# A change to a kernel

A Trainium2 kernel in raw Bass. Each change is traced through the code before it is run; then its result is given, and at the end why.

## The inputs

From the reference program:

~~~python
kernel_name = 'mk_macaron_d1_jaxref_r8_b28879'
_drawn_inputs = setup_inputs
def setup_inputs(seed: int=0):
    np.random.seed(seed)
    _w = jnp.asarray
    def _L0_attn_setup():
        import jax, jax.numpy as jnp
        import numpy as np
        D_MODEL = 256
        D_HEAD = 128
        N_HEADS = 16
        D_LATENT = 64
        B = 2
        S = 256
        key = jax.random.key(seed)
        ks = jax.random.split(key, 6)
        sc = 0.02
        return {'x': jax.random.normal(ks[0], (B, S, D_MODEL), jnp.float32), 'W_down': jax.random.normal(ks[1], (D_LATENT, D_MODEL), jnp.float32) * sc, 'W_uk': jax.random.normal(ks[2], (N_HEADS * D_HEAD, D_LATENT), jnp.float32) * sc, 'W_uv': jax.random.normal(ks[3], (N_HEADS * D_HEAD, D_LATENT), jnp.float32) * sc, 'W_q': jax.random.normal(ks[4], (N_HEADS * D_HEAD, D_MODEL), jnp.float32) * sc, 'W_o': jax.random.normal(ks[5], (D_MODEL, N_HEADS * D_HEAD), jnp.float32) * sc}
    _L0_attn_in = _L0_attn_setup()
    def _L0_ffn_setup():
        import jax, jax.numpy as jnp
        import numpy as np
        import math
        NUM_EXPERTS = 12
        TOP_K = 2
        CAP_FACTOR = 1.25
        key = jax.random.key(seed)
        k0, k1, k2, k3, k4 = jax.random.split(key, 5)
        B, S, H, F = (4, 512, 256, 32)
        hidden_states = jax.random.normal(k0, (B, S, H), jnp.float32)
        gate_w = jax.random.normal(k1, (NUM_EXPERTS, H), jnp.float32) * 0.02
        w1 = jax.random.normal(k2, (NUM_EXPERTS, F, H), jnp.float32) * 0.02
        w2 = jax.random.normal(k3, (NUM_EXPERTS, H, F), jnp.float32) * 0.02
        w3 = jax.random.normal(k4, (NUM_EXPERTS, F, H), jnp.float32) * 0.02
        return dict(hidden_states=hidden_states, gate_w=gate_w, w1=w1, w2=w2, w3=w3)
    _L0_ffn_in = _L0_ffn_setup()
    _d = {'L0_attn_x': _L0_attn_in['x'], 'L0_attn_W_down': _L0_attn_in['W_down'], 'L0_attn_W_uk': _L0_attn_in['W_uk'], 'L0_attn_W_uv': _L0_attn_in['W_uv'], 'L0_attn_W_q': _L0_attn_in['W_q'], 'L0_attn_W_o': _L0_attn_in['W_o'], 'L0_ffn_gate_w': _L0_ffn_in['gate_w'], 'L0_ffn_w1': _L0_ffn_in['w1'], 'L0_ffn_w2': _L0_ffn_in['w2'], 'L0_ffn_w3': _L0_ffn_in['w3']}
    _x0 = _d['L0_attn_x']
    _d['L0_attn_x'] = jax.random.normal(jax.random.fold_in(jax.random.key(seed), 1), (2, 512, 256), dtype=_x0.dtype)
    del _x0
    return _d
def setup_inputs(seed=0):
    import zlib
    import numpy as np
    out = dict(_drawn_inputs(seed))
    spreads = {}
    factors = {'L0_attn_W_down': 7.206,
     'L0_attn_W_uk': 8.0,
     'L0_attn_W_uv': 6.324,
     'L0_attn_W_q': 8.0,
     'L0_attn_W_o': 6.436,
     'L0_ffn_gate_w': 8.0,
     'L0_ffn_w1': 8.0,
     'L0_ffn_w2': 8.0,
     'L0_ffn_w3': 8.0}
    for name, (base, spread) in spreads.items():
        noise = np.random.default_rng([zlib.crc32(name.encode()), seed]).standard_normal(out[name].shape)
        drawn = base * np.exp(spread * noise) if base else spread * noise
        out[name] = jnp.asarray(drawn.astype(out[name].dtype))
    for name, factor in factors.items():
        out[name] = (out[name] * factor).astype(out[name].dtype)
    return out
~~~

## The kernel

This version passes the check below. Parts that the changes do not touch are left out, as marked.

~~~python
import concourse.bass as bass
from concourse import mybir
from contextlib import ExitStack
def bass_macaron_moe_mla_moe(
    nc: bass.Bass,
    x_in: bass.AP,
    W_down: bass.AP,
    W_uk: bass.AP,
    W_uv: bass.AP,
    W_q: bass.AP,
    W_o: bass.AP,
    gate_w: bass.AP,
    w1: bass.AP,
    w2: bass.AP,
    w3: bass.AP,
    out: bass.AP,
):
    F32 = mybir.dt.float32
    BF16 = mybir.dt.bfloat16
    FP16 = mybir.dt.float16
    I32 = mybir.dt.int32
    ALU = mybir.AluOpType
    ACT = mybir.ActivationFunctionType
    AX = mybir.AxisListType
    P = 128
    B, SEQ, D = x_in.shape
    T = B * SEQ
    NB = T // P
    SB = SEQ // P
    DC = D // P
    HALF = T // 2
    HB = HALF // P
    E, F, _ = w1.shape
    EF = E * F
    FC = EF // P
    EPC = P // F
    CAP = -(-T * 5 // (E * 4))
    LAT = W_down.shape[0]
    H = W_uk.shape[0] // P
    NP = H // 2
    SCALE = 1.0 / float(P) ** 0.5
    EPS = 1e-5
    HUGE = 1.5e38
    HEAD_UNITS = [[(0, 2, 0), (0, 0, 3 * P)], [(0, 3, 0)], [(0, 1, 0), (1, 1, 2 * P)],
                  [(1, 2, 0), (1, 0, 3 * P)], [(1, 3, 0)]]
    HU = len(HEAD_UNITS)
    UNITS = 2 * HU
    SEQ_DONE = {2: 0, 4: 1}
    SCORE_BANK = [0, 1, 2, 0, 1, 2, 0, 1, 2, 1]
    HELD_BY = [-4, -1, -2, 0, 1, 2, 3, 4, 5, 7]
    x_d = x_in.rearrange("b s d -> (b s) d").rearrange("(n p) d -> p n d", p=P)
    out_d = out.rearrange("b s d -> (b s) d").rearrange("(n p) d -> p n d", p=P)
    ctx = ExitStack()
    with ctx:
        def sb(name, shape, dt):
            return ctx.enter_context(nc.sbuf_tensor(name, shape, dt))
        def sem(name):
            return ctx.enter_context(nc.semaphore(name))
# ... lines 59 to 61 left out
        onesb = sb("onesb", [P, P], BF16)
# ... lines 63 to 66 left out
        X = sb("X", [P, NB, D], F32)
        xn = sb("xn", [P, NB, D], F32)
        xT = sb("xT", [P, DC, T], F32)
        xT_hi = sb("xT_hi", [P, DC, T], FP16)
# ... lines 71 to 99 left out
        w3n = sb("w3n", [P, FC, D], F32)
# ... lines 101 to 103 left out
        gateT = sb("gateT", [P, DC, E], F32)
# ... lines 105 to 127 left out
        nmax = sb("nmax", [P, UNITS, 2], F32)
        rsum = sb("rsum", [P, B, SB], F32)
        cst = sb("cst", [P, B, SB, LAT], F32)
        bank = [ctx.enter_context(nc.psum_tensor(f"bank{i}", [P, 512], F32)) for i in range(8)]
        ld = {n: sem(f"ld_{n}") for n in ("x0", "x1", "gate", "w1", "w3", "w2", "wd", "wq", "wuk", "wuv", "wo")}
        consts = sem("consts")
        const_step = sem("const_step")
        var_ready = [sem(f"var_ready{i}") for i in range(3)]
        std_ready = [sem(f"std_ready{i}") for i in range(3)]
        xn_ready = [sem(f"xn_ready{i}") for i in range(3)]
        xT_ps = [sem(f"xT_ps{i}") for i in range(3)]
        xT_32 = [sem(f"xT_32_{i}") for i in range(2)]
        xThi_ready = [sem(f"xThi_ready{i}") for i in range(3)]
        xTlo_ready = [sem(f"xTlo_ready{i}") for i in range(3)]
        lg_ps = [sem(f"lg_ps{i}") for i in range(2)]
# ... lines 143 to 150 left out
        z_ready = [sem(f"z_ready{i}") for i in range(2)]
# ... lines 152 to 156 left out
        hTlo_dve = [sem(f"hTlo_dve{i}") for i in range(2)]
        y_ps = [sem(f"y_ps{i}") for i in range(2)]
        x_added = [sem(f"x_added{i}") for i in range(3)]
        w_ps = sem("w_ps")
        w_hi = sem("w_hi")
        w_lo = sem("w_lo")
        m_ps = sem("m_ps")
        m_hi = sem("m_hi")
        m_lo = sem("m_lo")
        woT_ps = sem("woT_ps")
        woT_ready = sem("woT_ready")
        n_ps = sem("n_ps")
        n_hi = sem("n_hi")
# ... lines 170 to 197 left out
        def weight_splits():
            for n, wT in enumerate((w1T, w3T)):
                for c in range(DC):
                    yield bank[2 * n + c][:, 0:EF], [t[:, c, :] for t in wT]
            yield bank[4][:, 0:2 * D], [t[:, 0:2, :].rearrange("p j d -> p (j d)") for t in w2T]
            yield bank[5][:, 0:D], [t[:, 2, :] for t in w2T]
            src = bank[5][:, D:D + DC * LAT].rearrange("p (c l) -> p c l", c=DC)
            yield src.unsqueeze(2).to_broadcast([P, DC, 2, LAT]), [t[:, :, :, :] for t in wdT]
        N_W = 2 * DC + 3
        GATE_AT = D + DC * LAT
        def tokens(t):
            return slice(t * HALF, (t + 1) * HALF)
        def blk(n):
            return slice(n * P, (n + 1) * P)
        def beyond(i, j):
            return isinstance(i, int) and i * UNITS + j >= NP * UNITS
        @block.sync
        def _(sp):
            sp.dma_start(X[:, 0:HB, :], x_d[:, 0:HB, :]).then_inc(ld["x0"], 16)
            sp.dma_start(X[:, HB:NB, :], x_d[:, HB:NB, :]).then_inc(ld["x1"], 16)
            sp.dma_start(gaten[:, :], gate_w).then_inc(ld["gate"], 16)
            for c in range(DC):
                sp.dma_start(w2n[:, c, :].rearrange("p (e f) -> p e f", e=E),
                             w2[:, blk(c), :].rearrange("e p f -> p e f")).then_inc(ld["w2"], 16)
            sp.dma_start(wdn[:, :], W_down).then_inc(ld["wd"], 16)
            sp.dma_start(wq, W_q.rearrange("(h p) d -> p h d", p=P)).then_inc(ld["wq"], 16)
            sp.dma_start(wuk[:, :, :], W_uk.rearrange("(h p) l -> p h l", p=P)).then_inc(ld["wuk"], 16)
            sp.dma_start(wo, W_o.rearrange("(c p) n -> p c n", p=P)).then_inc(ld["wo"], 16)
            sp.dma_start(wuv[:, :, :], W_uv.rearrange("(h p) l -> p h l", p=P)).then_inc(ld["wuv"], 16)
            sp.wait_ge(woT_ready, 8)
            with sp.Fori(0, NP) as i:
                for t in range(2):
                    sp.wait_ge(u_lo, i * 2 + (t + 1))
                    for side in range(2):
                        for part in range(2):
                            sp.dma_start(uc[LAT * part:LAT * (part + 1), bass.ds(i * 2 + side, 1), tokens(t)],
                                         stage[LAT * side:LAT * (side + 1), 0, part:part + 1, tokens(t)]).then_inc(u_moved[t], 16)
            for n in range(NB):
                sp.wait_ge(x_added[2], n + 1)
                sp.dma_start(out_d[:, n, :], X[:, n, :]).then_inc(stored, 16)
            sp.wait_ge(stored, 16 * NB)
        @block.gpsimd
        def _(pool):
            nc.gpsimd.memset(ident[:, :], 0.0)
            nc.gpsimd.memset(tri[:, :], 1.0)
            nc.gpsimd.memset(onesb[:, :], 1.0)
            nc.gpsimd.memset(maskneg[:, :], 0.0)
            nc.gpsimd.memset(sel[:, :, :], 0.0)
            nc.gpsimd.memset(lat[:, :, LAT:LAT + 1], 1.0)
            nc.gpsimd.iota(rank_i[:, :, :], pattern=[[0, NB], [-1, E]], base=E, channel_multiplier=0).then_inc(const_step, 1)
            pool.wait_ge(const_step, 1)
            nc.gpsimd.affine_select(out=ident[:, :], in_=ident[:, :], compare_op=ALU.not_equal, fill=1.0,
                                    base=0, pattern=[[-1, P]], channel_multiplier=1)
            nc.gpsimd.affine_select(out=tri[:, :], in_=tri[:, :], compare_op=ALU.is_ge, fill=0.0,
                                    base=0, pattern=[[1, P]], channel_multiplier=-1)
            nc.gpsimd.affine_select(out=maskneg[:, :], in_=maskneg[:, :], compare_op=ALU.is_ge, fill=-1e30,
                                    base=0, pattern=[[-1, P]], channel_multiplier=1)
            nc.gpsimd.tensor_copy(rank[:, :, :], rank_i[:, :, :])
            nc.gpsimd.affine_select(out=sel[:, :, :], in_=sel[:, :, :], compare_op=ALU.not_equal, fill=1.0,
                                    base=0, pattern=[[EPC, FC], [1, EPC], [0, F]], channel_multiplier=-1).then_inc(const_step, 1)
            pool.wait_ge(const_step, 2)
            nc.gpsimd.tensor_copy(identb[:, :], ident[:, :])
            nc.gpsimd.affine_select(out=sel[:, :, :], in_=sel[:, :, :], compare_op=ALU.not_equal, fill=1.0,
                                    base=E, pattern=[[EPC, FC], [1, EPC], [0, F]], channel_multiplier=-1).then_inc(consts, 1)
            def ffn(L):
                k = 0
                for t in range(2):
                    for c in range(DC):
                        k += 1
                        pool.wait_ge(xThi_ready[2 * L], k)
                        nc.gpsimd.tensor_tensor(xT_lo[:, c, tokens(t)], xT[:, c, tokens(t)], xT_hi[:, c, tokens(t)],
                                                ALU.subtract).then_inc(xTlo_ready[2 * L], 1)
                for s in range(0, 2 * FC, 2):
                    t, j = divmod(s, FC)
                    pool.wait_ge(hThi_ready[L], s + 1)
                    nc.gpsimd.tensor_tensor(hT_lo[:, j, tokens(t)], g[:, j, tokens(t)], hT_hi[:, j, tokens(t)],
                                            ALU.subtract).then_inc(hTlo_pool[L], 1)
            ffn(0)
            pool.wait_ge(n_hi, 4)
            with pool.Fori(0, H - 1) as h:
                for b in range(B):
                    pool.wait_ge(ctx_free, h * B + (B + b + 1))
                    nc.gpsimd.tensor_copy(c_hi[:, SB * b:SB * (b + 1), bass.ts(h, LAT)], cst[:, b, :, :]).then_inc(chi_ready, 1)
                    pool.wait_ge(chi_ready, h * B + (b + 1))
                    nc.gpsimd.tensor_tensor(c_lo[:, SB * b:SB * (b + 1), bass.ts(h, LAT)], cst[:, b, :, :],
                                            c_hi[:, SB * b:SB * (b + 1), bass.ts(h, LAT)], ALU.subtract).then_inc(clo_ready, 1)
            ffn(1)
        @block.scalar
        def _(act):
            act.dma_start(w1n[:, :, :], w1.rearrange("e f d -> (e f) d").rearrange("(j p) d -> p j d", p=P)).then_inc(ld["w1"], 16)
            act.dma_start(w3n[:, :, :], w3.rearrange("e f d -> (e f) d").rearrange("(j p) d -> p j d", p=P)).then_inc(ld["w3"], 16)
            def layernorm_std(i, t):
                act.wait_ge(var_ready[i], t + 1)
                half = slice(t * HB, (t + 1) * HB)
                nc.scalar.activation(std[:, half], ve[:, half], ACT.Sqrt).then_inc(std_ready[i], 1)
            def split_xT(L, t):
                for c in range(DC):
                    act.wait_ge(xT_32[L], DC * t + c + 1)
                    nc.scalar.copy(xT_hi[:, c, tokens(t)], xT[:, c, tokens(t)]).then_inc(xThi_ready[2 * L], 1)
            def ffn(L):
                def copy_h1(s):
                    act.wait_ge(h_ps[L], s + 1)
                    if s >= 2:
                        act.wait_ge(z_ready[L], s - 1)
                    nc.scalar.copy(h1c[:, s % 2, :], bank[2 * (s % 2)][:, :]).then_inc(h1_ready[L], 1)
                def silu(s):
                    t, j = divmod(s, FC)
                    act.wait_ge(z_ready[L], s + 1)
                    nc.scalar.activation(g[:, j, tokens(t)], g[:, j, tokens(t)], ACT.Silu).then_inc(silu_ready[L], 1)
                def split_h(s):
                    t, j = divmod(s, FC)
                    act.wait_ge(hw_ready[L], s + 1)
                    nc.scalar.copy(hT_hi[:, j, tokens(t)], g[:, j, tokens(t)]).then_inc(hThi_ready[L], 1)
                copy_h1(0)
                copy_h1(1)
                split_xT(L, 1)
                silu(0)
                silu(1)
                act.wait_ge(dlt_ready[L], 1)
                nc.scalar.activation(e2[:, :], dlt[:, :], ACT.Exp).then_inc(e2_ready[L], 1)
                for s in range(2, 2 * FC - 1):
                    copy_h1(s)
                    if s > 2:
                        silu(s - 1)
                split_h(0)
                copy_h1(5)
                silu(4)
                split_h(1)
                silu(5)
                for s in range(2, 2 * FC):
                    split_h(s)
            layernorm_std(0, 0)
            for k, (src, dst) in enumerate(weight_splits()):
                act.wait_ge(w_ps, N_W if k >= N_W - 2 else k + 1)
                nc.scalar.copy(dst[0], src).then_inc(w_hi, 1)
                if k == 2 * DC - 1:
                    split_xT(0, 0)
                    layernorm_std(0, 1)
            ffn(0)
            for k in range(4):
                act.wait_ge(m_ps, k + 1)
                c, hg = divmod(k, 2)
                nc.scalar.activation(Mq[0][:, c, 8 * hg:8 * hg + 8, :].rearrange("p h l -> p (h l)"), bank[4 + k][:, :],
                                     ACT.Copy, scale=SCALE).then_inc(m_hi, 1)
            layernorm_std(1, 0)
            layernorm_std(1, 1)
            for k in range(8):
                act.wait_ge(woT_ps, k + 1)
                nc.scalar.copy(woT[:, 2 * k:2 * k + 2, :].rearrange("p h d -> p (h d)"), bank[k % 4][:, :]).then_inc(woT_ready, 1)
            for k in range(2 * DC):
                t, c = divmod(k, DC)
                act.wait_ge(xT_ps[1], k + 1)
                nc.scalar.copy(xT_hi[:, c, tokens(t)], bank[k][:, :]).then_inc(xThi_ready[1], 1)
            def split_queries(i, t):
                if not isinstance(i, int):
                    act.wait_ge(u_moved[t], i * 64)
                act.wait_ge(u_ps, i * 2 + (t + 1))
                nc.scalar.copy(stage[:, 0, 0, tokens(t)], bank[7][:, :]).then_inc(u_hi, 1)
            def exponent(i, j):
                u = j % UNITS
                act.wait_ge(max_ready, i * UNITS + (j + 1))
                for n, (b, q, at) in enumerate(HEAD_UNITS[u % HU]):
                    cols = slice(at, at + P * (q + 1))
                    last = nc.scalar.activation(prob[:, u % 2, cols], bank[SCORE_BANK[u]][:, cols], ACT.Exp,
                                                bias=nmax[:, u, n:n + 1])
                last.then_inc(prob_ready, 1)
            def split(i, j):
                act.wait_ge(pT_ps, i * UNITS + (j + 1))
                nc.scalar.copy(pT_hi[:, j % 2, :], bank[3 + j % 2][:, :]).then_inc(pThi_ready, 1)
            def attention_step(i, j, queries=True):
                if not beyond(i, j + 3):
                    exponent(i, j + 3)
                if queries and j in (1, 3):
                    split_queries(i + 1, j // 2)
                if not beyond(i, j + 2):
                    split(i, j + 2)
            split_queries(0, 0)
            for t in range(2):
                act.wait_ge(lat_ps, t + 1)
                nc.scalar.copy(latT_hi[:, tokens(t)], bank[4 + t][:, :]).then_inc(lat_hi, 1)
            act.wait_ge(lat_ps, 3)
            nc.scalar.copy(lat[:, :, 0:LAT], bank[6][:, :].rearrange("p (n l) -> p n l", n=NB)).then_inc(lat_hi, 1)
            split_queries(0, 1)
            for k in range(4):
                act.wait_ge(n_ps, k + 1)
                nc.scalar.copy(Nv[0][:, 2 * k:2 * k + 2, :].rearrange("p h d -> p (h d)"), bank[k][:, :]).then_inc(n_hi, 1)
            exponent(0, 0)
            exponent(0, 1)
# ... lines 386 to 392 left out
            for j in range(1, UNITS):
                attention_step(NP - 1, j, queries=False)
                if j in (UNITS - 2, UNITS - 1):
                    b = j - (UNITS - 2)
                    act.wait_ge(ctx_free, (H - 1) * B + B + b + 1)
                    nc.scalar.copy(c_hi[:, SB * b:SB * (b + 1), (H - 1) * LAT:H * LAT], cst[:, b, :, :]).then_inc(chi_last, 1)
            def context_hi(r, waited):
                act.wait_ge(cT_ps, waited)
                nc.scalar.copy(stage[:, r, 0, :], bank[2 * r][:, :].bitcast(BF16)).then_inc(cThi_ready, 1)
            context_hi(0, 1)
            with act.Fori(0, NB // 2 - 1) as i:
# ... lines 404 to 411 left out
        def _(dve):
            steps = [0]
            def link(ins):
                steps[0] += 1
                ins.then_inc(dve_step, 1)
                dve.wait_ge(dve_step, steps[0])
            def variances(i, t):
                half = range(HB * t, HB * (t + 1))
                if i == 0:
                    dve.wait_ge(ld[f"x{t}"], 16)
                for n in half:
                    last = nc.vector.bn_stats(st[:, n, :], X[:, n, :])
                link(last)
                for n in half:
                    last = nc.vector.bn_aggr(mv[:, n, :], st[:, n, :])
                link(last)
                nc.vector.tensor_scalar_add(ve[:, HB * t:HB * (t + 1)], mv[:, HB * t:HB * (t + 1), 1], EPS).then_inc(var_ready[i], 1)
            def normalise_tokens(i, t):
                dve.wait_ge(std_ready[i], t + 1)
                link(nc.vector.reciprocal(rstd[:, HB * t:HB * (t + 1)], std[:, HB * t:HB * (t + 1)]))
                for n in range(HB * t, HB * (t + 1)):
                    nc.vector.tensor_scalar(xn[:, n, :], X[:, n, :], mv[:, n, 0:1], rstd[:, n:n + 1],
                                            ALU.subtract, ALU.mult).then_inc(xn_ready[i], 1)
            def copy_xT(L, t):
                for c in range(DC):
                    dve.wait_ge(xT_ps[2 * L], DC * t + c + 1)
                    nc.vector.tensor_copy(xT[:, c, tokens(t)], bank[6 - 2 * t + c][:, :]).then_inc(xT_32[L], 1)
            def split_weights(ks):
                for k, (src, dst) in enumerate(weight_splits()):
                    if k in ks:
                        dve.wait_ge(w_hi, N_W if k >= N_W - 2 else k + 1)
                        nc.vector.tensor_tensor(dst[1], src, dst[0], ALU.subtract).then_inc(w_lo, 1)
            def over_experts(v):
                return v.unsqueeze(2).to_broadcast([P, NB, E])
            def choose(src, k):
                link(nc.vector.reduce_max(top[:, k, :], src, AX.X))
                link(nc.vector.tensor_tensor(eq[:, :, :], src, over_experts(top[:, k, :]), ALU.is_equal))
                link(nc.vector.tensor_tensor(tb[:, :, :], eq[:, :, :], rank[:, :, :], ALU.mult))
                link(nc.vector.reduce_max(tr[:, k, :], tb[:, :, :], AX.X))
                link(nc.vector.tensor_tensor(chosen[:, k, :, :], tb[:, :, :], over_experts(tr[:, k, :]), ALU.is_equal))
            def ffn(L):
                def product(s):
                    t, j = divmod(s, FC)
                    dve.wait_ge(h1_ready[L], s + 1)
                    nc.vector.tensor_tensor(g[:, j, tokens(t)], h1c[:, s % 2, :], bank[2 * (s % 2) + 1][:, :],
                                            ALU.mult).then_inc(z_ready[L], 1)
                def weigh(s):
                    t, j = divmod(s, FC)
                    dve.wait_ge(wexp_ps[L], s + 1)
                    dve.wait_ge(silu_ready[L], s + 1)
                    nc.vector.tensor_tensor(g[:, j, tokens(t)], g[:, j, tokens(t)], bank[5 + 2 * (s % 2)][:, :],
                                            ALU.mult).then_inc(hw_ready[L], 1)
                def split_h(s):
                    t, j = divmod(s, FC)
                    dve.wait_ge(hThi_ready[L], s + 1)
                    nc.vector.tensor_tensor(hT_lo[:, j, tokens(t)], g[:, j, tokens(t)], hT_hi[:, j, tokens(t)],
                                            ALU.subtract).then_inc(hTlo_dve[L], 1)
                product(0)
                product(1)
                dve.wait_ge(lg_ps[L], 1)
                link(nc.vector.tensor_copy(lg[:, :, :], bank[6][:, 0:NB * E].rearrange("p (n e) -> p n e", n=NB)))
                choose(lg[:, :, :], 0)
                link(nc.vector.tensor_scalar(cp[:, :, :], chosen[:, 0, :, :], -0.5, -2.0 * HUGE, ALU.add, ALU.mult))
                link(nc.vector.tensor_tensor(l2[:, :, :], lg[:, :, :], cp[:, :, :], ALU.min))
                choose(l2[:, :, :], 1)
                nc.vector.tensor_tensor(dlt[:, :], top[:, 1, :], top[:, 0, :], ALU.subtract).then_inc(dlt_ready[L], 1)
                dve.wait_ge(dlt_ready[L], 1)
                product(2)
                dve.wait_ge(e2_ready[L], 1)
                link(nc.vector.tensor_scalar_add(den[:, :], e2[:, :], 1.0))
                link(nc.vector.reciprocal(rec[:, :], den[:, :]))
                nc.vector.tensor_scalar(rw[:, 0, :], rec[:, :], 0.5, None, ALU.mult)
                link(nc.vector.scalar_tensor_tensor(out=rw[:, 1, :], in0=rec[:, :], scalar=0.5, in1=e2[:, :],
                                                    op0=ALU.mult, op1=ALU.mult))
# ... lines 486 to 491 left out
                    last = nc.vector.tensor_tensor(kept[:, k, :, :], kept[:, k, :, :], over_experts(rw[:, k, :]), ALU.mult)
                link(last)
                link(nc.vector.tensor_tensor(wgt[:, :, :], kept[:, 0, :, :], kept[:, 1, :, :], ALU.add))
                link(nc.vector.tensor_copy(wgt_hl[:, :, 0, :], wgt[:, :, :]))
                nc.vector.tensor_tensor(wgt_hl[:, :, 1, :], wgt[:, :, :], wgt_hl[:, :, 0, :],
                                        ALU.subtract).then_inc(wgt_ready[L], 1)
                product(3)
                dve.wait_ge(wgtT_ps[L], 1)
                nc.vector.tensor_copy(wgtT[:, :], bank[6][0:2 * E, :].bitcast(BF16)).then_inc(wgtT_ready[L], 1)
                product(4)
                weigh(0)
                weigh(1)
                product(5)
                weigh(2)
                split_h(1)
                weigh(3)
                weigh(4)
                split_h(3)
                weigh(5)
                split_h(5)
                for n in range(NB):
                    dve.wait_ge(y_ps[L], n + 1)
                    nc.vector.tensor_tensor(X[:, n, :], X[:, n, :], bank[n % 4][:, 0:D], ALU.add).then_inc(x_added[2 * L], 1)
                dve.wait_ge(x_added[2 * L], NB)
            variances(0, 0)
            normalise_tokens(0, 0)
            split_weights(range(2 * DC))
            copy_xT(0, 0)
            variances(0, 1)
            normalise_tokens(0, 1)
            split_weights(range(2 * DC, N_W))
            nc.vector.tensor_copy(gateT[:, :, :], bank[5][:, GATE_AT:GATE_AT + DC * E].rearrange("p (c e) -> p c e", c=DC)).then_inc(w_lo, 1)
            copy_xT(0, 1)
            dve.wait_ge(consts, 1)
            ffn(0)
            variances(1, 0)
            variances(1, 1)
            for k in range(4):
                dve.wait_ge(m_hi, k + 1)
# ... lines 531 to 536 left out
            for k in range(2 * DC):
                t, c = divmod(k, DC)
                dve.wait_ge(xThi_ready[1], k + 1)
                nc.vector.tensor_tensor(xT_lo[:, c, tokens(t)], bank[k][:, :], xT_hi[:, c, tokens(t)],
                                        ALU.subtract).then_inc(xTlo_ready[1], 1)
            def split_queries(i, t):
                dve.wait_ge(u_hi, i * 2 + (t + 1))
                nc.vector.tensor_tensor(stage[:, 0, 1, tokens(t)], bank[7][:, :], stage[:, 0, 0, tokens(t)],
                                        ALU.subtract).then_inc(u_lo, 1)
            def row_max(i, j):
                u = j % UNITS
                dve.wait_ge(s_ps, i * UNITS + (j + 1))
                parts = HEAD_UNITS[u % HU]
                src = bank[SCORE_BANK[u]]
                if len({q for _, q, _ in parts}) == 1:
                    last = nc.vector.tensor_reduce(nmax[:, u, 0:len(parts)], src[:, :].rearrange("p (a n) -> p a n", a=len(parts)),
                                                   AX.X, ALU.max, negate=True)
                else:
                    for n, (b, q, at) in enumerate(parts):
                        last = nc.vector.tensor_reduce(nmax[:, u, n:n + 1], src[:, at:at + P * (q + 1)], AX.X, ALU.max, negate=True)
                last.then_inc(max_ready, 1)
            def split(i, j):
                dve.wait_ge(pThi_ready, i * UNITS + (j + 1))
                nc.vector.tensor_tensor(pT_lo[:, j % 2, :], bank[3 + j % 2][:, :], pT_hi[:, j % 2, :],
                                        ALU.subtract).then_inc(pTlo_ready, 1)
            def normalise(i, side, b):
                src = bank[5 + b][:, 0:SB * (LAT + 1)].rearrange("p (q l) -> p q l", q=SB)
                dve.wait_ge(ctx_ps, i * (2 * B) + (side * B + b + 1))
                nc.vector.reciprocal(rsum[:, b, :], src[:, :, LAT]).then_inc(rsum_ready, 1)
                dve.wait_ge(clo_ready, i * (2 * B) + (side * B + 1 + b))
                dve.wait_ge(rsum_ready, i * (2 * B) + (side * B + b + 1))
                nc.vector.tensor_tensor(cst[:, b, :, :], src[:, :, 0:LAT],
                                        rsum[:, b, :].unsqueeze(2).to_broadcast([P, SB, LAT]), ALU.mult).then_inc(ctx_free, 1)
            def attention_step(i, j, queries=True):
                if not beyond(i, j + 1):
                    split(i, j + 1)
                if queries and j in (1, 3):
                    split_queries(i + 1, j // 2)
                if not beyond(i, j + 4):
                    row_max(i, j + 4)
                side, unit = divmod(j - 1, HU)
                if j and unit in SEQ_DONE:
                    normalise(i, side, SEQ_DONE[unit])
# ... lines 580 to 607 left out
            def context_lo(r, waited):
                dve.wait_ge(cThi_ready, waited)
                nc.vector.tensor_copy(stage[:, r, 1, :], bank[2 * r + 1][:, :].bitcast(BF16)).then_inc(cTlo_ready, 1)
            def add_attention(r, n, waited):
                dve.wait_ge(attn_ps, waited)
                nc.vector.tensor_tensor(X[:, bass.ds(n, 1), :], X[:, bass.ds(n, 1), :],
                                        bank[4 + r][:, 0:D].unsqueeze(1), ALU.add).then_inc(x_added[1], 1)
            context_lo(0, 1)
            with dve.Fori(0, NB // 2 - 1) as i:
# ... lines 617 to 619 left out
                add_attention(1, i * 2 + 1, i * 2 + 2)
            dve.wait_ge(x_added[1], NB - 2)
            variances(2, 0)
            context_lo(1, NB)
            add_attention(0, NB - 2, NB - 1)
            normalise_tokens(2, 0)
            copy_xT(1, 0)
            add_attention(1, NB - 1, NB)
            dve.wait_ge(x_added[1], NB)
            variances(2, 1)
            normalise_tokens(2, 1)
            copy_xT(1, 1)
            ffn(1)
        @block.tensor
        def _(pe):
            mm = nc.tensor.matmul
            def split_product(dst, left, right, K, start=True, stop=True):
                terms = [(0, 0, k) for k in range(K)] + [(0, 1, k) for k in range(K)] + [(1, 0, k) for k in range(K)]
                for n, (a, b, k) in enumerate(terms):
                    last = mm(dst, left(k)[a], right(k)[b], start=start and n == 0, stop=stop and n == len(terms) - 1)
                return last
            def transpose_xn(i, t, banks):
                pe.wait_ge(xn_ready[i], HB * (t + 1))
                for c in range(DC):
                    for n in range(HB):
                        last = nc.tensor.transpose(bank[banks + c][:, blk(n)], xn[:, HB * t + n, blk(c)], ident[:, :])
                    last.then_inc(xT_ps[i], 1)
            def ffn(L):
                def hidden(s, between=()):
                    t, j = divmod(s, FC)
                    done = 0
                    between = list(between)
                    pe.wait_ge(xThi_ready[2 * L], DC * (t + 1))
                    if s >= 2:
                        pe.wait_ge(z_ready[L], s - 1)
                    for part, wparts in ((0, (0, 1)), (1, (0,))):
                        if part:
                            pe.wait_ge(xTlo_ready[2 * L], DC * (t + 1))
                        for n, wT in enumerate((w1T, w3T)):
                            for w in wparts:
                                for k in range(DC):
                                    last = mm(bank[2 * (s % 2) + n][:, :], wT[w][:, k, blk(j)], (xT_hi, xT_lo)[part][:, k, tokens(t)],
                                              start=(part == 0 and w == 0 and k == 0), stop=(part == 1 and k == DC - 1))
                                    done += 1
                                    if between and between[0][0] == done:
                                        between.pop(0)[1]()
                    last.then_inc(h_ps[L], 1)
                def spread(s):
                    t, j = divmod(s, FC)
                    if s >= 2:
                        pe.wait_ge(hw_ready[L], s - 1)
                    mm(bank[5 + 2 * (s % 2)][:, :], sel[:, j, :], wgtT[:, tokens(t)], start=True, stop=True).then_inc(wexp_ps[L], 1)
                if L == 0:
                    pe.wait_ge(w_lo, 2 * DC)
                hidden(0)
                hidden(1)
                if L == 0:
                    pe.wait_ge(w_lo, N_W + 1)
                else:
                    pe.wait_ge(x_added[1], NB)
                transpose_xn(2 * L, 1, 4)
                for t in range(2):
                    pe.wait_ge(xT_32[L], DC * (t + 1))
                    for n in range(HB * t, HB * (t + 1)):
                        for c in range(DC):
                            last = mm(bank[6][:, n * E:(n + 1) * E], xT[:, c, blk(n)], gateT[:, c, :], start=(c == 0), stop=(c == DC - 1))
                last.then_inc(lg_ps[L], 1)
                def positions():
                    pe.wait_ge(dlt_ready[L], 1)
                    picks = chosen[:, :, :, :].rearrange("p s n e -> p (s n e)")
                    G = 2 * NB
                    mm(bank[5][:, 0:G * E], tri[:, :], picks, start=True, stop=False)
                    for k in range(1, G):
                        last = mm(bank[5][:, k * E:G * E], onesb[:, :], picks[:, 0:(G - k) * E], start=False, stop=(k == G - 1))
                    last.then_inc(pos_ps[L], 1)
                def transpose_weights():
                    pe.wait_ge(wgt_ready[L], 1)
                    for n in range(NB):
                        last = nc.tensor.transpose(bank[6][0:2 * E, :].bitcast(BF16)[:, blk(n)],
                                                   wgt_hl[:, n, :, :].rearrange("p a e -> p (a e)"), identb[:, :])
                    last.then_inc(wgtT_ps[L], 1)
                def first_spreads():
                    pe.wait_ge(wgtT_ready[L], 1)
                    spread(0)
                    spread(1)
                hidden(2)
                hidden(3, [(6, positions)])
                hidden(4, [(4, transpose_weights)])
                hidden(5, [(4, first_spreads)])
                for s in range(2, 2 * FC):
                    spread(s)
                pe.wait_ge(z_ready[L], 2 * FC)
                for n in range(NB):
                    t = n // HB
                    pe.wait_ge(hThi_ready[L], FC * (t + 1))
                    if n >= 4:
                        pe.wait_ge(x_added[2 * L], n - 3)
                    for part, wparts in ((0, (0, 1)), (1, (0,))):
                        if part:
                            pe.wait_ge(hTlo_pool[L], (2, 3)[t])
                            pe.wait_ge(hTlo_dve[L], (1, 3)[t])
                        for w in wparts:
                            for k in range(FC):
                                last = mm(bank[n % 4][:, 0:D], (hT_hi, hT_lo)[part][:, k, blk(n)], w2T[w][:, k, :],
                                          start=(part == 0 and w == 0 and k == 0), stop=(part == 1 and k == FC - 1))
                    last.then_inc(y_ps[L], 1)
            pe.wait_ge(consts, 1)
            for n, (wn, key) in enumerate(((w1n, "w1"), (w3n, "w3"))):
                pe.wait_ge(ld[key], 16)
                for c in range(DC):
                    for j in range(FC):
                        last = nc.tensor.transpose(bank[2 * n + c][:, blk(j)], wn[:, j, blk(c)], ident[:, :])
                    last.then_inc(w_ps, 1)
            transpose_xn(0, 0, 6)
            pe.wait_ge(ld["w2"], 16 * DC)
            for j in range(FC):
                for c in range(DC):
                    at = (j % 2) * D + c * P
                    last = nc.tensor.transpose(bank[4 + j // 2][:, at:at + P], w2n[:, c, blk(j)], ident[:, :])
                if j >= 1:
                    last.then_inc(w_ps, 1)
            pe.wait_ge(ld["gate"], 16)
            pe.wait_ge(ld["wd"], 16)
            for c in range(DC):
                nc.tensor.transpose(bank[5][:, GATE_AT + c * E:GATE_AT + (c + 1) * E], gaten[:, blk(c)], ident[0:E, 0:E])
# ... lines 745 to 747 left out
            ffn(0)
            pe.wait_ge(ld["wq"], 16)
            pe.wait_ge(ld["wuk"], 16)
            for k in range(4):
                c, hg = divmod(k, 2)
                for h in range(8):
                    last = mm(bank[4 + k][:, LAT * h:LAT * (h + 1)], wq[:, 8 * hg + h, blk(c)], wuk[:, 8 * hg + h, :], start=True, stop=True)
                last.then_inc(m_ps, 1)
            pe.wait_ge(x_added[0], NB)
            pe.wait_ge(ld["wo"], 16)
            for k in range(8):
                if k >= 4:
# ... lines 760 to 768 left out
            def queries(i, t):
                if not (isinstance(i, int) and t == 0):
                    pe.wait_ge(u_lo, i * 2 + t)
                split_product(bank[7][:, :],
                              lambda k: [m[:, k, bass.ds(i * 2, 2), :].rearrange("p h l -> p (h l)") for m in Mq],
                              lambda k: [xT_hi[:, k, tokens(t)], xT_lo[:, k, tokens(t)]], DC).then_inc(u_ps, 1)
# ... lines 775 to 791 left out
            def transposes(i, j):
                pe.wait_ge(prob_ready, i * UNITS + (j + 1))
                if not (isinstance(i, int) and i == 0 and j < 2):
                    pe.wait_ge(pTlo_ready, i * UNITS + (j - 1))
                for k in range(SB):
                    last = nc.tensor.transpose(bank[3 + j % 2][:, blk(k)], prob[:, j % 2, blk(k)], ident[:, :])
                last.then_inc(pT_ps, 1)
# ... lines 799 to 813 left out
            def attention_step(i, j, with_queries=True):
                if not beyond(i, j + 4):
                    scores(i, j + 4)
                if with_queries and j in (1, 3):
                    queries(i + 1, j // 2)
                context(i, j)
                if not beyond(i, j + 2):
                    transposes(i, j + 2)
# ... lines 822 to 856 left out
            def transpose_context(r, n):
                for part, src in enumerate((c_hi, c_lo)):
                    for k in range(NP):
                        last = nc.tensor.transpose(bank[2 * r + part][:, :].bitcast(BF16)[:, blk(k)], src[:, n, blk(k)], identb[:, :])
                last.then_inc(cT_ps, 1)
            def project(r, waited):
                pe.wait_ge(cTlo_ready, waited)
                split_product(bank[4 + r][:, 0:D],
                              lambda k: [stage[:, r, part, blk(k)] for part in range(2)],
                              lambda k: [m[:, k, :] for m in Nv], NP).then_inc(attn_ps, 1)
# ... lines 867 to 877 left out
_INS = ['L0_attn_x', 'L0_attn_W_down', 'L0_attn_W_uk', 'L0_attn_W_uv', 'L0_attn_W_q', 'L0_attn_W_o',
        'L0_ffn_gate_w', 'L0_ffn_w1', 'L0_ffn_w2', 'L0_ffn_w3']
_OUTS = [((2, 512, 256), 'float32')]
def kernel(**inputs):
# ... lines 882 to 887 left out
    for name in _INS:
        a = _np.ascontiguousarray(inputs[name])
        arrays[f"in_{name}_dram"] = a
        args.append(nc.dram_tensor(f"in_{name}_dram", a.shape, _mybir.dt.from_np(a.dtype), kind="ExternalInput").ap())
    for i, (shape, dtype) in enumerate(_OUTS):
        dt = _mybir.dt.from_np(_np.dtype(dtype))
        args.append(nc.dram_tensor(f"out_{i}_dram", shape, dt, kind="ExternalOutput").ap())
# ... lines 895 to 899 left out
~~~

## The check

Each version is built for the chip and then run in the instruction-level simulator with its race detector on. The run must end, and the outputs must be finite and agree with the reference within bounds. A version can fail by a data race, a semaphore race, a deadlock, NaN or inf, wrong values, a read of memory that it has not written, or a refusal by the build. The simulator fills memory that was never written with NaN and refuses most reads of bytes that still belong to an earlier tile. The race detector takes semaphore waits and drains, with what follows from them, as order. Queue order serves between TensorE's matmuls and transposes, except in the row-tile case below; on another engine it does not order a compute instruction's write after an earlier compute instruction's read, whatever the distance. It also counts as data races, when nothing orders them, two engines on one PSUM bank and 32-partition quadrant, reads included; two matmuls from different row tiles of one tiling mode into one bank and quadrant; and two Pool instructions in which different Q7 cores both read or both write the same 16 partitions, the cores being counted from each operand's start partition. A wait on an engine's compute instruction covers its earlier compute instructions. Most reads of SBUF or PSUM bytes last written under another tensor's name are refused, padding included.

## Change 1, to the kernel above

~~~diff
--- before.py
+++ after.py
@@ -131,6 +131,7 @@
         bank = [ctx.enter_context(nc.psum_tensor(f"bank{i}", [P, 512], F32)) for i in range(8)]
         ld = {n: sem(f"ld_{n}") for n in ("x0", "x1", "gate", "w1", "w3", "w2", "wd", "wq", "wuk", "wuv", "wo")}
         consts = sem("consts")
+        ones_ready = sem("ones_ready")
         const_step = sem("const_step")
         var_ready = [sem(f"var_ready{i}") for i in range(3)]
         std_ready = [sem(f"std_ready{i}") for i in range(3)]
@@ -213,8 +214,8 @@
             return isinstance(i, int) and i * UNITS + j >= NP * UNITS
         @block.sync
         def _(sp):
-            sp.dma_start(X[:, 0:HB, :], x_d[:, 0:HB, :]).then_inc(ld["x0"], 16)
-            sp.dma_start(X[:, HB:NB, :], x_d[:, HB:NB, :]).then_inc(ld["x1"], 16)
+            sp.dma_start(X[:, 0:HB // 2, :], x_d[:, 0:HB // 2, :]).then_inc(ld["x0"], 16)
+            sp.dma_start(w3n[:, :, :], w3.rearrange("e f d -> (e f) d").rearrange("(j p) d -> p j d", p=P)).then_inc(ld["w3"], 16)
             sp.dma_start(gaten[:, :], gate_w).then_inc(ld["gate"], 16)
             for c in range(DC):
                 sp.dma_start(w2n[:, c, :].rearrange("p (e f) -> p e f", e=E),
@@ -238,9 +239,9 @@
             sp.wait_ge(stored, 16 * NB)
         @block.gpsimd
         def _(pool):
+            nc.gpsimd.memset(onesb[:, :], 1.0).then_inc(ones_ready, 1)
             nc.gpsimd.memset(ident[:, :], 0.0)
             nc.gpsimd.memset(tri[:, :], 1.0)
-            nc.gpsimd.memset(onesb[:, :], 1.0)
             nc.gpsimd.memset(maskneg[:, :], 0.0)
             nc.gpsimd.memset(sel[:, :, :], 0.0)
             nc.gpsimd.memset(lat[:, :, LAT:LAT + 1], 1.0)
@@ -264,10 +265,10 @@
                 for t in range(2):
                     for c in range(DC):
                         k += 1
-                        pool.wait_ge(xThi_ready[2 * L], k)
+                        pool.wait_ge(xThi_ready[2 * L] if t else xT_32[L], k)
                         nc.gpsimd.tensor_tensor(xT_lo[:, c, tokens(t)], xT[:, c, tokens(t)], xT_hi[:, c, tokens(t)],
                                                 ALU.subtract).then_inc(xTlo_ready[2 * L], 1)
-                for s in range(0, 2 * FC, 2):
+                for s in (0, 1, 3):
                     t, j = divmod(s, FC)
                     pool.wait_ge(hThi_ready[L], s + 1)
                     nc.gpsimd.tensor_tensor(hT_lo[:, j, tokens(t)], g[:, j, tokens(t)], hT_hi[:, j, tokens(t)],
@@ -284,16 +285,20 @@
             ffn(1)
         @block.scalar
         def _(act):
+            act.dma_start(X[:, HB // 2:HB, :], x_d[:, HB // 2:HB, :]).then_inc(ld["x0"], 16)
             act.dma_start(w1n[:, :, :], w1.rearrange("e f d -> (e f) d").rearrange("(j p) d -> p j d", p=P)).then_inc(ld["w1"], 16)
-            act.dma_start(w3n[:, :, :], w3.rearrange("e f d -> (e f) d").rearrange("(j p) d -> p j d", p=P)).then_inc(ld["w3"], 16)
+            act.dma_start(X[:, HB:NB, :], x_d[:, HB:NB, :]).then_inc(ld["x1"], 16)
             def layernorm_std(i, t):
                 act.wait_ge(var_ready[i], t + 1)
                 half = slice(t * HB, (t + 1) * HB)
                 nc.scalar.activation(std[:, half], ve[:, half], ACT.Sqrt).then_inc(std_ready[i], 1)
             def split_xT(L, t):
                 for c in range(DC):
-                    act.wait_ge(xT_32[L], DC * t + c + 1)
-                    nc.scalar.copy(xT_hi[:, c, tokens(t)], xT[:, c, tokens(t)]).then_inc(xThi_ready[2 * L], 1)
+                    act.wait_ge(xT_32[L] if t else xT_ps[2 * L], DC * t + c + 1)
+                    nc.scalar.copy(xT_hi[:, c, tokens(t)], xT[:, c, tokens(t)] if t else bank[6 + c][:, :]).then_inc(xThi_ready[2 * L], 1)
+                if t == 0:
+                    for c in range(DC):
+                        nc.scalar.copy(xT[:, c, tokens(t)], bank[6 + c][:, :]).then_inc(xT_32[L], 1)
             def ffn(L):
                 def copy_h1(s):
                     act.wait_ge(h_ps[L], s + 1)
@@ -315,16 +320,18 @@
                 silu(1)
                 act.wait_ge(dlt_ready[L], 1)
                 nc.scalar.activation(e2[:, :], dlt[:, :], ACT.Exp).then_inc(e2_ready[L], 1)
-                for s in range(2, 2 * FC - 1):
-                    copy_h1(s)
-                    if s > 2:
-                        silu(s - 1)
+                copy_h1(2)
+                copy_h1(3)
+                silu(2)
+                silu(3)
                 split_h(0)
+                split_h(1)
+                copy_h1(4)
+                silu(4)
+                split_h(2)
                 copy_h1(5)
-                silu(4)
-                split_h(1)
                 silu(5)
-                for s in range(2, 2 * FC):
+                for s in range(3, 2 * FC):
                     split_h(s)
             layernorm_std(0, 0)
             for k, (src, dst) in enumerate(weight_splits()):
@@ -332,7 +339,7 @@
                 nc.scalar.copy(dst[0], src).then_inc(w_hi, 1)
                 if k == 2 * DC - 1:
                     split_xT(0, 0)
-                    layernorm_std(0, 1)
+            layernorm_std(0, 1)
             ffn(0)
             for k in range(4):
                 act.wait_ge(m_ps, k + 1)
@@ -418,7 +425,7 @@
             def variances(i, t):
                 half = range(HB * t, HB * (t + 1))
                 if i == 0:
-                    dve.wait_ge(ld[f"x{t}"], 16)
+                    dve.wait_ge(ld[f"x{t}"], 16 * (2 - t))
                 for n in half:
                     last = nc.vector.bn_stats(st[:, n, :], X[:, n, :])
                 link(last)
@@ -432,10 +439,10 @@
                 for n in range(HB * t, HB * (t + 1)):
                     nc.vector.tensor_scalar(xn[:, n, :], X[:, n, :], mv[:, n, 0:1], rstd[:, n:n + 1],
                                             ALU.subtract, ALU.mult).then_inc(xn_ready[i], 1)
-            def copy_xT(L, t):
+            def copy_xT(L):
                 for c in range(DC):
-                    dve.wait_ge(xT_ps[2 * L], DC * t + c + 1)
-                    nc.vector.tensor_copy(xT[:, c, tokens(t)], bank[6 - 2 * t + c][:, :]).then_inc(xT_32[L], 1)
+                    dve.wait_ge(xT_ps[2 * L], DC + c + 1)
+                    nc.vector.tensor_copy(xT[:, c, tokens(1)], bank[4 + c][:, :]).then_inc(xT_32[L], 1)
             def split_weights(ks):
                 for k, (src, dst) in enumerate(weight_splits()):
                     if k in ks:
@@ -476,7 +483,6 @@
                 choose(l2[:, :, :], 1)
                 nc.vector.tensor_tensor(dlt[:, :], top[:, 1, :], top[:, 0, :], ALU.subtract).then_inc(dlt_ready[L], 1)
                 dve.wait_ge(dlt_ready[L], 1)
-                product(2)
                 dve.wait_ge(e2_ready[L], 1)
                 link(nc.vector.tensor_scalar_add(den[:, :], e2[:, :], 1.0))
                 link(nc.vector.reciprocal(rec[:, :], den[:, :]))
@@ -495,19 +501,20 @@
                 link(nc.vector.tensor_copy(wgt_hl[:, :, 0, :], wgt[:, :, :]))
                 nc.vector.tensor_tensor(wgt_hl[:, :, 1, :], wgt[:, :, :], wgt_hl[:, :, 0, :],
                                         ALU.subtract).then_inc(wgt_ready[L], 1)
-                product(3)
+                product(2)
                 dve.wait_ge(wgtT_ps[L], 1)
                 nc.vector.tensor_copy(wgtT[:, :], bank[6][0:2 * E, :].bitcast(BF16)).then_inc(wgtT_ready[L], 1)
-                product(4)
+                product(3)
                 weigh(0)
                 weigh(1)
+                product(4)
+                weigh(2)
+                weigh(3)
+                split_h(2)
                 product(5)
-                weigh(2)
-                split_h(1)
-                weigh(3)
                 weigh(4)
-                split_h(3)
                 weigh(5)
+                split_h(4)
                 split_h(5)
                 for n in range(NB):
                     dve.wait_ge(y_ps[L], n + 1)
@@ -516,12 +523,11 @@
             variances(0, 0)
             normalise_tokens(0, 0)
             split_weights(range(2 * DC))
-            copy_xT(0, 0)
             variances(0, 1)
-            normalise_tokens(0, 1)
             split_weights(range(2 * DC, N_W))
             nc.vector.tensor_copy(gateT[:, :, :], bank[5][:, GATE_AT:GATE_AT + DC * E].rearrange("p (c e) -> p c e", c=DC)).then_inc(w_lo, 1)
-            copy_xT(0, 1)
+            normalise_tokens(0, 1)
+            copy_xT(0)
             dve.wait_ge(consts, 1)
             ffn(0)
             variances(1, 0)
@@ -623,12 +629,11 @@
             context_lo(1, NB)
             add_attention(0, NB - 2, NB - 1)
             normalise_tokens(2, 0)
-            copy_xT(1, 0)
             add_attention(1, NB - 1, NB)
             dve.wait_ge(x_added[1], NB)
             variances(2, 1)
             normalise_tokens(2, 1)
-            copy_xT(1, 1)
+            copy_xT(1)
             ffn(1)
         @block.tensor
         def _(pe):
@@ -661,7 +666,7 @@
                                     last = mm(bank[2 * (s % 2) + n][:, :], wT[w][:, k, blk(j)], (xT_hi, xT_lo)[part][:, k, tokens(t)],
                                               start=(part == 0 and w == 0 and k == 0), stop=(part == 1 and k == DC - 1))
                                     done += 1
-                                    if between and between[0][0] == done:
+                                    while between and between[0][0] <= done:
                                         between.pop(0)[1]()
                     last.then_inc(h_ps[L], 1)
                 def spread(s):
@@ -671,19 +676,23 @@
                     mm(bank[5 + 2 * (s % 2)][:, :], sel[:, j, :], wgtT[:, tokens(t)], start=True, stop=True).then_inc(wexp_ps[L], 1)
                 if L == 0:
                     pe.wait_ge(w_lo, 2 * DC)
+                def logits(n):
+                    if n % HB == 0:
+                        pe.wait_ge(xT_32[L], DC * (n // HB + 1))
+                    for c in range(DC):
+                        last = mm(bank[6][:, n * E:(n + 1) * E], xT[:, c, blk(n)], gateT[:, c, :], start=(c == 0), stop=(c == DC - 1))
+                    if n == NB - 1:
+                        last.then_inc(lg_ps[L], 1)
+                def second_half():
+                    if L == 0:
+                        pe.wait_ge(w_lo, N_W + 1)
+                    else:
+                        pe.wait_ge(x_added[1], NB)
+                    transpose_xn(2 * L, 1, 4)
                 hidden(0)
-                hidden(1)
-                if L == 0:
-                    pe.wait_ge(w_lo, N_W + 1)
-                else:
-                    pe.wait_ge(x_added[1], NB)
-                transpose_xn(2 * L, 1, 4)
-                for t in range(2):
-                    pe.wait_ge(xT_32[L], DC * (t + 1))
-                    for n in range(HB * t, HB * (t + 1)):
-                        for c in range(DC):
-                            last = mm(bank[6][:, n * E:(n + 1) * E], xT[:, c, blk(n)], gateT[:, c, :], start=(c == 0), stop=(c == DC - 1))
-                last.then_inc(lg_ps[L], 1)
+                hidden(1, [(6, second_half)] + [(6 + 1 + n, lambda n=n: logits(n)) for n in range(HB)])
+                for n in range(HB, NB):
+                    logits(n)
                 def positions():
                     pe.wait_ge(dlt_ready[L], 1)
                     picks = chosen[:, :, :, :].rearrange("p s n e -> p (s n e)")
@@ -698,19 +707,20 @@
                         last = nc.tensor.transpose(bank[6][0:2 * E, :].bitcast(BF16)[:, blk(n)],
                                                    wgt_hl[:, n, :, :].rearrange("p a e -> p (a e)"), identb[:, :])
                     last.then_inc(wgtT_ps[L], 1)
-                def first_spreads():
+                def spreads(*chunks):
                     pe.wait_ge(wgtT_ready[L], 1)
-                    spread(0)
-                    spread(1)
+                    for s in chunks:
+                        spread(s)
                 hidden(2)
-                hidden(3, [(6, positions)])
-                hidden(4, [(4, transpose_weights)])
-                hidden(5, [(4, first_spreads)])
-                for s in range(2, 2 * FC):
-                    spread(s)
-                pe.wait_ge(z_ready[L], 2 * FC)
+                hidden(3, [(6, positions), (12, transpose_weights)])
+                hidden(4, [(6, lambda: spreads(0, 1))])
+                hidden(5, [(4, lambda: spreads(2, 3))])
+                spread(4)
                 for n in range(NB):
                     t = n // HB
+                    if n == 2:
+                        spread(5)
+                        pe.wait_ge(z_ready[L], 2 * FC)
                     pe.wait_ge(hThi_ready[L], FC * (t + 1))
                     if n >= 4:
                         pe.wait_ge(x_added[2 * L], n - 3)
@@ -723,7 +733,10 @@
                                 last = mm(bank[n % 4][:, 0:D], (hT_hi, hT_lo)[part][:, k, blk(n)], w2T[w][:, k, :],
                                           start=(part == 0 and w == 0 and k == 0), stop=(part == 1 and k == FC - 1))
                     last.then_inc(y_ps[L], 1)
-            pe.wait_ge(consts, 1)
+            pe.wait_ge(ones_ready, 1)
+            for _ in range(12):
+                mm(bank[7][:, :], onesb[:, :], onesb[:, :].unsqueeze(1).to_broadcast([P, 512 // P, P]), start=True, stop=True)
+            pe.wait_ge(const_step, 2)
             for n, (wn, key) in enumerate(((w1n, "w1"), (w3n, "w3"))):
                 pe.wait_ge(ld[key], 16)
                 for c in range(DC):
~~~

### Trace

1. Constants: NB=8, HB=4, DC=2, FC=3, N_W=7. The hunks, in order:
- New semaphore `ones_ready`.
- SP loads `X[:,0:2]` on `ld["x0"]` and takes over `w3n`.
- Pool writes `onesb` first, with the increment.
- Pool waits `xT_32` for t=0; its `hT_lo` chunks become 0, 1, 3.
- ACT loads `X[:,2:4]` (`x0`) and `X[:,4:8]` (`x1`); `split_xT(L,0)` reads banks 6, 7 into `xT_hi` and `xT`.
- ACT `ffn` is reordered.
- `layernorm_std(0,1)` moves after the weight copies.
- DVE waits `x0` at 32, `x1` at 16.
- `copy_xT` handles t=1 only (banks 4, 5).
- DVE `ffn` is reordered; its `hT_lo` chunks become 2, 4, 5.
- `copy_xT(0,0)` and `copy_xT(1,0)` go; `normalise_tokens(0,1)` moves later.
- PE: `while` in `hidden`; `second_half` and `logits(0..3)` inside `hidden(1)`; spreads and the `z_ready` wait move.
- PE: 12 warm-up matmuls into bank 7; `const_step` 2 replaces `consts`.

2. Loads. Two DMAs share `x0`; can a wait pass early? The Trainium skill page "DMA: Bandwidth & Descriptors" warns that a partial count proves nothing. The printed wait is `16 * (2 - t)` = 32 at t=0, the full sum. `x1` and `w3` keep one DMA each and a wait of 16.

3. Constants and the removed `consts` wait. `ident` and `tri` are finished before the instruction that raises `const_step` to 2, so the new wait covers them. `identb` and the last `sel` pass come later on Pool. PE reads `identb` after `wgt_ready` and `sel` after `wgtT_ready`, both raised in DVE's `ffn`, which follows `dve.wait_ge(consts, 1)`. The chain holds.

4. Warm-up. `onesb` is bf16 in SBUF, written before `ones_ready`. The moving pattern is [128, 4, 128], dim 0 the partition, a zero step in the free part, 512 columns into one fp32 bank, each with start and stop. Results are 128.0. The Trainium skill does not say whether a zero step on a moving operand is accepted; this remains a small build risk. `transpose_xn(0, 0, 6)` overwrites bank 7 later on the same PE queue with full-array tiles, and ACT reads it only after `xT_ps[0]` 2.

5. `xT_32[L]` now has two incrementing engines. Can DVE's increment meet a wait meant for ACT's? ACT gives 1, 2; DVE gives 3, 4 after `xT_ps >= 3`. That transpose sits in `hidden(1)`, after `hidden(0)` waited `xTlo_ready >= 2`, which Pool raises after `xT_32 >= 2`. So 1 and 2 always come from ACT. Pool's wait at k=1 names ACT's first `xT` copy, which covers both earlier `xT_hi` copies. At t=1, k=3, 4 on `xThi_ready` are the t=1 copies, each behind `xT_32` 3, 4.

6. Banks 6, 7, 4, 5 at L=0. ACT alone now reads the t=0 transposes in 6 and 7. `logits(0)` writes bank 6 after `xT_32 >= 2`, past ACT's four reads, and reads `gateT` after `second_half` waited `w_lo >= 8` (7 splits plus the `gateT` copy). The same wait frees banks 4, 5, since DVE's reads follow `w_hi` 5 and 7. `hidden` has 8+4=12 matmuls; entries 6 to 10 all fire. The open groups in banks 2, 3 are untouched by starts in banks 4, 5, 6: the Trainium skill page "PSUM — Partial Sum Buffer" confines a start's clearing to its own bank. `logits(4)` waits `xT_32 >= 4`.

7. Cycle in the prologue? `h_ps` 2 now needs `xn_ready[0]` 8. DVE: `variances(0,1)`, splits 4 to 6 (`w_hi` 7), `normalise_tokens(0,1)` (`std_ready` 2). ACT finishes its 7 copies and `layernorm_std(0,1)` before `copy_h1(1)` waits `h_ps` 2. PE's `w_ps` increments precede `ffn(0)`. Nothing waits backwards.

8. FFN progress, run by hand. `hidden(2)` needs z 1; `hidden(3)` needs z 2, `xThi` 4, `dlt_ready`, `xTlo` 4, then `wgt_ready` at done=12. DVE reaches `wgt_ready` through `e2_ready` and the positions (those lines are left out), with no product in the printed path. `product(2)` needs `copy_h1(2)` (`h_ps` 3): z=3. `wgtT` follows. `product(3)` needs `h_ps` 4: z=4. `hidden(4)` (z 3) spreads 0, 1; `weigh(0)`, `weigh(1)`; ACT `silu(2)`, `silu(3)`, `split_h(0)`, `split_h(1)`, `copy_h1(4)`; `product(4)`: z=5. `hidden(5)` (z 4) spreads 2, 3 at hw 1, 2; `weigh(2)`, `weigh(3)`; ACT `silu(4)`, `split_h(2)`; DVE `split_h(2)`; `copy_h1(5)`, `product(5)`: z=6. `spread(4)` needs hw 3, `spread(5)` at n=2 needs hw 4; `weigh(4)`, `weigh(5)` follow. Every count reaches 6.

9. The `z_ready >= 6` wait moved to n=2. Are banks 0 and 1 free at n=0, 1? Bank 0 was last read by ACT's `copy_h1(4)`; `hThi_ready >= 3` names `split_h(2)`, later on ACT, so it is covered. Bank 1 was last read by `product(4)`; `spread(4)` waited `hw_ready >= 3`, which is `weigh(2)`, now placed after `product(4)`. Banks 2, 3 (s=5) are written at n=2, 3, after z 6, which also follows `copy_h1(5)`. All four are ordered.

10. `hT_lo` counts. t=0 needs chunks 0, 1, 2: Pool 2 gives 0, 1 and DVE 1 gives 2. t=1 needs 3, 4, 5: Pool 3 gives 3 and DVE 3 gives 4, 5. The unchanged `(2, 3)[t]` and `(1, 3)[t]` fit the new split, and each chunk has one writer. At n=4 to 7, `hThi` 6 and `x_added` n−3 are reachable, since DVE's adds follow `split_h(5)`.

11. Spread banks. Bank 5: `copy_xT` read, positions (after `dlt_ready`), spreads 0, 2, 4 behind `wgtT_ready`, hw 1, hw 3. Bank 7: spreads 1, 3, 5 behind `wgtT_ready`, hw 2, hw 4. Bank 6: the weight transposes follow `wgt_ready`, after the `lg` copy. The later `Mq` matmuls into banks 4 to 7 follow `hTlo_dve >= 3`, past `weigh(5)` and the `wgtT` copy.

12. L=1. The ACT call of `split_xT(1,0)` and `layernorm_std(2,·)` and the PE tail are left out. The removed `copy_xT(1,0)` takes the waits `xT_ps[2]` 1, 2 from DVE; the next DVE writes to `X` and `xn` are `X` block 7 and `xn` blocks 4 to 7, which the t=0 transposes do not read. `split_xT`'s new wait `xT_ps[2]` is upstream of its old one, so it adds no cycle. `second_half` keeps `x_added[1] >= NB` before banks 4, 5, and steps 5, 8 to 11 apply with L=1.

13. No fault was found on the printed lines. The riskiest new access is the y matmul into bank 1 at n=1 ahead of the z 6 wait, closed by `pe.wait_ge(hw_ready[L], s - 1)` in `spread(4)`. Residual risks are the broadcast moving operand at build and buffer sharing in the left-out declarations. The version is expected to pass.

Verdict before the run: it passes the check (chance of passing: 80 in 100).

### Result

The version passed the check.

## Why change 1 passed

A near version failed with a data race:

~~~text
PsumBankConflict: PSUM bank conflict (core 0): DVE READ(bank5) and the earlier Activation READ(bank5) both use PSUM bank 5, partitions 0-31, and nothing orders them: the earlier instruction is Activation instruction #16 and engine DVE is only synchronized with Activation instructions through #15.
Prior Instruction I-274 : ACT TensorCopy out=[dt.float32@gateT_set:[[24, 128], [1, 24]]] in=[dt.float32@bank5_set+384:[[512, 128], [1, 24]]]  update:S[gateT_ready]++1
[cut]
~~~

From that version to this one:

~~~diff
--- before.py
+++ after.py
@@ -162,5 +162,4 @@
         w_hi = sem("w_hi")
         w_lo = sem("w_lo")
-        gateT_ready = sem("gateT_ready")
         m_ps = sem("m_ps")
         m_hi = sem("m_hi")
@@ -341,5 +340,4 @@
                 if k == 2 * DC - 1:
                     split_xT(0, 0)
-            nc.scalar.copy(gateT[:, :, :], bank[5][:, GATE_AT:GATE_AT + DC * E].rearrange("p (c e) -> p c e", c=DC)).then_inc(gateT_ready, 1)
             layernorm_std(0, 1)
             ffn(0)
@@ -528,4 +526,5 @@
             variances(0, 1)
             split_weights(range(2 * DC, N_W))
+            nc.vector.tensor_copy(gateT[:, :, :], bank[5][:, GATE_AT:GATE_AT + DC * E].rearrange("p (c e) -> p c e", c=DC)).then_inc(w_lo, 1)
             normalise_tokens(0, 1)
             copy_xT(0)
@@ -668,5 +667,5 @@
                                               start=(part == 0 and w == 0 and k == 0), stop=(part == 1 and k == DC - 1))
                                     done += 1
-                                    if between and between[0][0] == done:
+                                    while between and between[0][0] <= done:
                                         between.pop(0)[1]()
                     last.then_inc(h_ps[L], 1)
@@ -687,11 +686,10 @@
                 def second_half():
                     if L == 0:
-                        pe.wait_ge(gateT_ready, 1)
-                        pe.wait_ge(w_lo, N_W)
+                        pe.wait_ge(w_lo, N_W + 1)
                     else:
                         pe.wait_ge(x_added[1], NB)
                     transpose_xn(2 * L, 1, 4)
                 hidden(0)
-                hidden(1, [(8, second_half)] + [(8 + 1 + n, lambda n=n: logits(n)) for n in range(HB)])
+                hidden(1, [(6, second_half)] + [(6 + 1 + n, lambda n=n: logits(n)) for n in range(HB)])
                 for n in range(HB, NB):
                     logits(n)
~~~

The easiest place to break was bank 5 in the prologue, which holds part of `w2`, `W_down` and the gate columns at `GATE_AT` = 256 + 2·64 = 384. The rule comes from the check and from the Trainium skill page "PSUM — Partial Sum Buffer": two engines on one bank and quadrant collide, reads and disjoint columns included.

In this version ACT's last prologue read of bank 5 raises `w_hi` to 7. Both DVE splits of that bank wait `dve.wait_ge(w_hi, N_W if k >= N_W - 2 else k + 1)`, which is 7 for k=5 and 6. The `gateT` copy follows them on DVE, so every DVE read comes after every ACT read.

The near version put the copy on ACT after the seven weight copies. I-274 reads `bank5_set+384`, 24 columns (DC·E), and raises `gateT_ready`. DVE waits only for `w_hi` 7, the ACT instruction before it, which matches "synchronized ... through #15" against #16. The DVE reader is not named; it is likely the k=5 or k=6 split.

Here the copy is the eighth `w_lo` increment, so `pe.wait_ge(w_lo, N_W + 1)` covers it before `transpose_xn(2 * L, 1, 4)` rewrites banks 4, 5 and before `logits` reads `gateT`. On the chip: not run.

The trace in hindsight. Step 6 carried the most weight: `w_lo >= 8` covers `gateT` and frees banks 4, 5, with DVE's reads behind `w_hi` 5 and 7. The near version kept those `w_hi` waits, but there `w_hi` 7 no longer named ACT's last read of bank 5. Step 13 named bank 1 at n=1 as riskiest; that access is closed as step 9 says. Step 8 rested on left-out lines (DVE's positions part), and step 12 on the left-out ACT call of `split_xT(1,0)` and the PE tail. The pass settles step 4's doubt for the build and simulator (the zero-step moving operand is accepted) and shows no conflict from the left-out declarations; the chip's behaviour is not run.

To carry over. When PSUM evacuations are reordered or moved between ScalarE and VectorE, list every reader of each bank, disjoint columns included, and check that the semaphore value one engine waits for covers the other engine's last access to that bank. Then check that the TensorE wait before the bank is rewritten covers every one of those reads.
